# A change to a kernel

A Trainium2 kernel in raw Bass. Each change is traced through the code before it is run; then its result is given, and at the end why.

## The inputs

From the reference program:

~~~python
kernel_name = 'mk_perceiver_d2_seqx_r4_f1c90a'
~~~

The reference program's inputs, by name, type and shape:

~~~text
x: float32 [8, 64, 512]
ctx_1024: float32 [8, 1601, 256]
mask_BxS2_bf1: bool [8, 1601]
L0_xattn_Wq: float32 [512, 512]
L0_xattn_bq: float32 [512]
L0_xattn_Wk: float32 [256, 512]
L0_xattn_bk: float32 [512]
L0_xattn_Wv: float32 [256, 512]
L0_xattn_bv: float32 [512]
L0_xattn_Wkv_dca: float32 [256, 1024]
L0_xattn_bkv_dca: float32 [1024]
L0_xattn_qn_w: float32 [32]
L0_xattn_qn_b: float32 [32]
L0_xattn_kn_w: float32 [32]
L0_xattn_kn_b: float32 [32]
L0_xattn_kn_dca_w: float32 [32]
L0_xattn_kn_dca_b: float32 [32]
L0_xattn_Wo: float32 [512, 512]
L0_xattn_bo: float32 [512]
L0_attn_W_Q: float32 [16, 128, 512]
L0_attn_W_K: float32 [16, 128, 512]
L0_attn_W_V: float32 [16, 128, 512]
L0_attn_W_O: float32 [16, 512, 128]
L0_ffn_gate_w: float32 [8, 512]
L0_ffn_w_up: float32 [1408, 512]
L0_ffn_w_gate: float32 [1408, 512]
L0_ffn_w_down: float32 [512, 1408]
L0_ffn_up_A: float32 [8, 16, 512]
L0_ffn_up_B: float32 [8, 1408, 16]
L0_ffn_gate_A: float32 [8, 16, 512]
L0_ffn_gate_B: float32 [8, 1408, 16]
L0_ffn_down_A: float32 [8, 16, 1408]
L0_ffn_down_B: float32 [8, 512, 16]
L1_xattn_Wq: float32 [512, 2048]
L1_xattn_Wk: float32 [256, 1024]
L1_xattn_Wv: float32 [256, 1024]
L1_xattn_Wo: float32 [2048, 512]
L1_attn_w_qkv: float32 [2560, 512]
L1_attn_w_o: float32 [512, 2048]
L1_ffn_w_up: float32 [1024, 512]
L1_ffn_w_down: float32 [512, 1024]
~~~

## The kernel

This version passes the check below. Parts that the changes do not touch are left out, as marked.

~~~python
from contextlib import ExitStack
import numpy as np
import concourse.bass as bass
import concourse.mybir as mybir
F32 = mybir.dt.float32
F32R = mybir.dt.float32r
BF16 = mybir.dt.bfloat16
U8 = mybir.dt.uint8
U32 = mybir.dt.uint32
ALU = mybir.AluOpType
ACT = mybir.ActivationFunctionType
AX = mybir.AxisListType
P = 128
B, S, D = 8, 64, 512
T = B * S // P
DC = D // P
KEYS, DKV = 1601, 256
CC = DKV // P
BANK = 512
FULL = KEYS // P
BIG = 1.0e30
# ... lines 22 to 32 left out
    def sb(self, name, shape, dt=F32):
        return self.stack.enter_context(self.nc.sbuf_tensor(f"{self.name}_{name}", shape, dt))
    def psum(self):
        return self.stack.enter_context(self.nc.psum_tensor(f"{self.name}_ps", [P, 8, BANK], F32))
    def sem(self, name):
        Stage.held.append(self.nc.alloc_semaphore(f"{self.name}_{name}"))
        return Stage.held[-1]
class Bank:
    def __init__(self, st, ps, index, uses):
        self.at, self.uses = ps[:, index, :], uses
# ... lines 43 to 73 left out
        self.sem, self.n = st.sem(name), 0
# ... lines 75 to 79 left out
    def __init__(self, st, c, ps, banks=(0, 1), transposed=True):
# ... lines 81 to 126 left out
def load_x(nc, c, x):
    with Stage(nc, "load") as st:
        loaded = st.sem("loaded")
        with nc.Block() as block:
            @block.sync
            def _(sp):
                sp.dma_start(c.X[:, :, :], x.rearrange("b s d -> (b s) d").rearrange("(t p) d -> p t d", p=P)
                             ).then_inc(loaded, 16)
                sp.dma_start(c.ident[:, :], c.tables["identity"]).then_inc(loaded, 16)
# ... lines 136 to 148 left out
class SmallSoftmax:
    def __init__(self, st, scale, mask, groups=T, keys=P):
        self.scale, self.mask, self.groups, self.keys = scale, mask, groups, keys
        self.logits = [st.sb(f"logits{i}", [P, groups, keys]) for i in range(2)]
        self.probs = [st.sb(f"probs{i}", [P, groups, keys]) for i in range(2)]
        self.rowmax = st.sb("rowmax", [P, 2, groups])
        self.rowsum = st.sb("rowsum", [P, 2, groups])
        self.scores_ready = st.sem("scores_ready")
        self.masked = st.sem("masked")
        self.max_done = st.sem("max_done")
        self.shifted = st.sem("shifted")
        self.exp_done = st.sem("exp_done")
        self.sum_done = st.sem("sum_done")
        self.inverse_done = st.sem("inverse_done")
        self.probs_ready = st.sem("probs_ready")
        self.probs_flipped = st.sem("probs_flipped")
    def vector_before_exp(self, v, bank, par, n, released=None):
        L = self.logits[par]
        v.wait_ge(self.scores_ready, n + 1)
        v.tensor_tensor(L[:, :, :], bank.rearrange("p (t k) -> p t k", t=self.groups), self.mask, ALU.add
                        ).then_inc(self.masked, 1)
        v.wait_ge(self.masked, n + 3)
        if released is not None:
            v.sem_inc(released, 1)
        v.tensor_reduce(self.rowmax[:, par, :], L[:, :, :], AX.X, ALU.max).then_inc(self.max_done, 1)
        v.wait_ge(self.max_done, n + 1)
        v.tensor_tensor(L[:, :, :], L[:, :, :], spread(self.rowmax[:, par, :], self.keys), ALU.subtract
                        ).then_inc(self.shifted, 1)
    def scalar_exp(self, act, par, n):
        act.wait_ge(self.shifted, n + 1)
        act.wait_ge(self.probs_flipped, n + 1)
        act.activation(self.probs[par][:, :, :], self.logits[par][:, :, :], ACT.Exp, scale=self.scale
                       ).then_inc(self.exp_done, 1)
    def vector_after_exp(self, v, par, n):
        R = self.probs[par]
        v.wait_ge(self.exp_done, n + 1)
        v.tensor_reduce(self.rowsum[:, par, :], R[:, :, :], AX.X, ALU.add).then_inc(self.sum_done, 1)
        v.wait_ge(self.sum_done, n + 1)
        v.reciprocal(self.rowsum[:, par, :], self.rowsum[:, par, :]).then_inc(self.inverse_done, 1)
        v.wait_ge(self.inverse_done, n + 1)
        v.tensor_tensor(R[:, :, :], R[:, :, :], spread(self.rowsum[:, par, :], self.keys), ALU.mult
                        ).then_inc(self.probs_ready, 1)
H0, HD0 = 16, 32
HG0 = H0 // 4
DCA = 16
# ... lines 194 to 213 left out
def cross_attention_0(nc, c, d):
    with Stage(nc, "x0") as st:
        ps = st.psum()
        qT = st.sb("qT", [P, HG0, B * S])
# ... lines 218 to 235 left out
def x0_queries_and_side_keys(nc, c, d, ps, qT, wkv, bk, kn, ctxT, load_context):
    with Stage(nc, "x0a") as st:
# ... lines 238 to 259 left out
        sm = SmallSoftmax(st, SCALE0, mask[:, :].unsqueeze(1).broadcast_to([P, 4 * T, 2 * DCA]), 4 * T, 2 * DCA)
# ... lines 261 to 286 left out
        with nc.Block() as block:
            @block.sync
            def _(sp):
                def load(sem, dst, src):
                    sp.dma_start(dst, src).then_inc(sem, 16)
# ... lines 292 to 301 left out
                for j in range(4):
                    rows = slice(32 * j, 32 * j + 32)
                    for tile, w, bias in ((qn, d["L0_xattn_qn_w"], d["L0_xattn_qn_b"]), (kn, d["L0_xattn_kn_w"], d["L0_xattn_kn_b"]),
                                          (sn, d["L0_xattn_kn_dca_w"], d["L0_xattn_kn_dca_b"])):
                        for i, a in enumerate((w, bias)):
                            sp.dma_start(tile[rows, i:i + 1], a.rearrange("(p a) -> p a", a=1)).then_inc(loaded_m, 16)
                sp.dma_start(mask[:, :], c.tables["side_mask"]).then_inc(loaded_mask, 16)
                load_context(sp, d["ctx_1024"][0])
            @block.gpsimd
            def _(g):
                ln.gpsimd(g)
                for j in range(4):
                    rows = slice(32 * j, 32 * j + 32)
# ... lines 315 to 335 left out
            def _(v):
# ... lines 337 to 359 left out
                def center_weight(s, k):
                    src = wraw[s][:, k, :] if k < CC else braw[:, D * s:D * s + D]
                    dst = (exact[:, k, s, 0, :].rearrange("p (h d) -> p h d", d=HD0) if k < CC
# ... lines 363 to 393 left out
            def _(pe):
                pe.sem_inc(sm.probs_flipped, 2)
                pe.sem_inc(sm.masked, 2)
# ... lines 397 to 438 left out
                def scores(g):
                    pe.wait_ge(sm.masked, g + 1)
# ... lines 441 to 443 left out
                    mm.then_inc(sm.scores_ready, 1)
                def flip(g):
                    pe.wait_ge(sm.probs_ready, g + 1)
# ... lines 447 to 452 left out
                    mm.then_inc(sm.probs_flipped, 1)
# ... lines 454 to 473 left out
            def _(act):
# ... lines 475 to 493 left out
                for j in range(4):
                    rows = slice(32 * j, 32 * j + 32)
                    act.activation(kside[rows, :, :, 32 * j:32 * j + 32],
                                   ps[rows, T % 2, :].rearrange("p (g t n) -> p g t n", g=HG0, t=T), ACT.Identity,
                                   scale=sn[rows, 0:1], bias=sn[rows, 1:2]).then_inc(scaled, 1)
                act.wait_ge(vs_ready, 1)
                for t in range(T):
                    for j in range(4):
                        rows = slice(32 * j, 32 * j + 32)
# ... lines 503 to 506 left out
                def tail(g):
                    act.wait_ge(sm.probs_flipped, g + 3)
# ... lines 509 to 522 left out
def x0_main_attention(nc, c, d, ps, qT, wkv, bk, kn, ctxT, y, load_context, y_loaded, load_output):
    with Stage(nc, "x0b") as st:
# ... lines 525 to 531 left out
        kT = st.sb("kT", [P, 2, KT * P])
        sq = [st.sb(f"sq{g}", [P, 4 * P]) for g in range(2)]
        vn = st.sb("vn", [P, KT, 2, 8 * HD0])
# ... lines 535 to 589 left out
        begun, scored, kept, max_done = st.sem("begun"), st.sem("scored"), st.sem("kept"), st.sem("max_done")
# ... lines 591 to 594 left out
        apart = st.sem("apart")
# ... lines 596 to 607 left out
        with nc.Block() as block:
# ... lines 609 to 615 left out
            def _(pe):
                def make(seq, e):
# ... lines 618 to 621 left out
                    if kind == "Y":
# ... lines 623 to 626 left out
                        pe.sem_inc(apart, 1)
# ... lines 628 to 650 left out
                    if kind == "T":
                        _, half, j = e
                        rows = 32 * chunks[j][1]
                        pe.wait_ge(w_kept, 8 * seq + (4 * half + j + 1))
                        pe.transpose(out[:, 0:rows], wsb[0:rows, :], c.ident[0:rows, 0:rows]).then_inc(w_turned, 1)
# ... lines 656 to 681 left out
                def scores(seq, n, g, r):
                    half, kt, i = n // KT, n % KT, 2 * g + r
                    rows = slice(64 * r, 64 * r + 64)
# ... lines 685 to 687 left out
                def step(part, seq, n):
                    if part == "first" and n == 0:
# ... lines 690 to 692 left out
                        mm.then_inc(begun, 1)
# ... lines 694 to 721 left out
                    if n < TILES:
# ... lines 723 to 725 left out
                        pe.wait_ge(begun, TILES * seq + n + 1)
# ... lines 727 to 732 left out
                        if after:
                            mm.then_inc(begun, 1)
# ... lines 735 to 746 left out
                    if t is not None:
# ... lines 748 to 754 left out
                        if kt == FULL:
                            pe.sem_inc(apart, 1)
                        for h in range(8):
                            g, rows = h // 4, slice(32 * (h % 4), 32 * (h % 4) + 32)
# ... lines 759 to 764 left out
            def _(g_):
                def deviations(seq, half, j):
                    t0, n = chunks[j]
                    whole = n - (t0 + n == KT)
                    g_.wait_ge(w_done, 8 * seq + (4 * half + j + 1))
                    g_.sem_inc(apart, 1)
# ... lines 771 to 776 left out
                def step(part, seq, n):
                    t = lagged(part, n, LAG_SUB)
                    if t is not None and t % KT and not (part == "last" and t >= LATE):
# ... lines 780 to 782 left out
                        if kt == 1:
                            g_.wait_ge(sum_flipped, 2 * seq + t // KT + 1)
                            old = ring[0:m, slot_of(seq, t - 1), :]
                        else:
                            g_.wait_ge(summed, (KT - 1) * (2 * seq + t // KT) + (kt - 1))
                        g_.wait_ge(exp_done, TILES * seq + (t + 1))
                        g_.sem_inc(apart, 1)
                        g_.tensor_tensor(total[half][0:m, :], old, src, ALU.add).then_inc(summed, 1)
# ... lines 791 to 793 left out
                steps(lambda e: deviations(0, e[1], e[2]) if e[0] == "T" else None, step)
            @block.vector
            def _(v):
                v.memset(qbd[:, :, :], 0.0).then_inc(zeroed, 1)
                v.memset(headsum[:, :], 0.0).then_inc(zeroed, 1)
                v.memset(kT[:, :, MAIN0:KT * P], 0.0).then_inc(zeroed, 1)
# ... lines 800 to 838 left out
                def step(part, seq, n):
# ... lines 840 to 897 left out
                    if f is not None:
# ... lines 899 to 901 left out
                        for j in range(4):
                            rows = slice(32 * j, 32 * j + 32)
# ... lines 904 to 908 left out
                        token = (seq if f >= 0 else seq - 1) * S
# ... lines 910 to 915 left out
            def _(act):
                def take(seq, e):
# ... lines 918 to 925 left out
                    if e[0] == "K":
# ... lines 927 to 930 left out
                        act.activation(kT[:, g, k0:k0 + n], src[:, 0:n], ACT.Identity, bias=bias).then_inc(k_done, 1)
# ... lines 932 to 935 left out
                    if e[0] == "W":
                        _, half, j = e
                        rows = 32 * chunks[j][1]
# ... lines 939 to 941 left out
                        act.activation(wsb[0:rows, :], src[0:rows, 0:P], ACT.Copy).then_inc(w_kept, 1)
# ... lines 943 to 956 left out
                for hp in range(2):
                    for bp in range(2):
                        src = ps[64 * bp:64 * bp + 64, M_BANK, 0:16 * T].rearrange("p (t k a) -> p t k a", t=T, a=2)
                        dst = qshift[64 * hp:64 * hp + 64, :].rearrange("p (t a k) -> p t a k", t=T, a=2)
# ... lines 961 to 963 left out
                def place_queries(seq, half):
                    for j in range(4):
                        rows = slice(32 * j, 32 * j + 32)
                        act.activation(qbd[rows, 2 * half:2 * half + 2, S * j:S * j + S],
                                       qT[rows, 2 * half:2 * half + 2, seq * S:seq * S + S], ACT.Identity,
                                       scale=kn[rows, 0:1]).then_inc(q_placed, 1)
# ... lines 970 to 1015 left out
HA, HDA = 16, 128
def self_attention_0(nc, c, d):
    with Stage(nc, "a0") as st:
# ... lines 1019 to 1023 left out
        wvT = [st.sb(f"wvT{u}", [P, DC * P]) for u in range(2)]
        woT = [split_pair(f"woT{u}", [P, D]) for u in range(2)]
        xT = split_pair("xT", [P, DC, B * S])
# ... lines 1027 to 1029 left out
        pT = [st.sb(f"pT{u}", [P, T * P]) for u in range(2)]
        causal = st.sb("causal", [P, P])
        ln = NormTranspose(st, c, ps)
        sm = SmallSoftmax(st, HDA ** -0.5, causal[:, :].unsqueeze(1).broadcast_to([P, T, P]))
# ... lines 1034 to 1081 left out
        with nc.Block() as block:
            @block.sync
            def _(sp):
# ... lines 1085 to 1090 left out
                for u in range(2):
                    load_qkv(u, slice(u, u + 1))
                    load_out(u, slice(u, u + 1))
                    if u == 0:
                        sp.dma_start(causal[:, :], c.tables["causal"]).then_inc(mask_loaded, 16)
# ... lines 1096 to 1105 left out
            def _(pe):
                pe.sem_inc(sm.probs_flipped, 2)
                pe.sem_inc(sm.masked, 2)
# ... lines 1109 to 1115 left out
                def body(part, i, first):
                    for off, op, k in plan(part):
# ... lines 1118 to 1143 left out
                        if op == "S":
# ... lines 1145 to 1150 left out
                            mm.then_inc(sm.scores_ready, 1)
                        if op == "F":
                            pe.wait_ge(sm.probs_ready, h + 1)
# ... lines 1154 to 1174 left out
            def _(act):
# ... lines 1176 to 1180 left out
                def body(part, i, first):
                    for off, op, k in plan(part):
# ... lines 1183 to 1189 left out
                        if op == "W" and k == 2:
                            act.activation(wvT[u][:, :], src, ACT.Copy).then_inc(done, 1)
# ... lines 1192 to 1200 left out
                        if op == "F":
                            act.sem_inc(sm.probs_flipped, 1)
                            act.activation(pT[u][:, :], src, ACT.Copy).then_inc(done, 1)
# ... lines 1204 to 1207 left out
            def _(v):
# ... lines 1209 to 1212 left out
                for t in range(T):
                    v.wait_ge(x_hi, t + 1)
                    rows = slice(t * P, (t + 1) * P)
                    split(v, xT[0][:, :, rows], xT[1][:, :, rows], c.xT[:, :, rows]).then_inc(x_done, 1)
# ... lines 1217 to 1255 left out
def ffn_routing(nc, c, d, ps, cb, mk, a0, ad, bdT):
    with Stage(nc, "fr") as st:
# ... lines 1258 to 1282 left out
        with nc.Block() as block:
            @block.sync
            def _(sp):
                for dst, src in ((gw[:, :], d["L0_ffn_gate_w"]), (pick[:, :, :], c.tables["pick"]), (expert[:, :], c.tables["expert"]),
                                 (an[0][:, :], d["L0_ffn_up_A"].rearrange("e r d -> (e r) d")),
                                 (an[1][:, :], d["L0_ffn_gate_A"].rearrange("e r d -> (e r) d"))):
                    sp.dma_start(dst, src).then_inc(loaded, 16)
# ... lines 1290 to 1390 left out
def ffn_hidden(nc, c, d, ps, cb, mk, a0, ad, bdT):
    with Stage(nc, "fh") as st:
# ... lines 1393 to 1401 left out
        xT = split_pair("xT", [P, DC, B * S])
# ... lines 1403 to 1421 left out
        apart = st.sem("apart")
# ... lines 1423 to 1464 left out
        with nc.Block() as block:
            @block.sync
            def _(sp):
                def load(u, m):
                    rows = bass.ds(m * P, P)
                    for k, w in enumerate((d["L0_ffn_w_up"], d["L0_ffn_w_gate"])):
                        sp.dma_start(wn[u][k][:, :], w[rows, :]).then_inc(loaded[u], 16)
                    sp.dma_start(adn[u][:, :], d["L0_ffn_down_A"][:, :, rows].rearrange("e r h -> (e r) h")).then_inc(loaded[u], 16)
                    for k, w in enumerate((d["L0_ffn_up_B"], d["L0_ffn_gate_B"])):
                        sp.dma_start(bn[u][k][:, :].rearrange("p (e r) -> p e r", e=E),
                                     w[:, rows, :].rearrange("e p r -> p e r")).then_inc(loaded[u], 16)
# ... lines 1476 to 1478 left out
                def reload(u, m):
                    sp.wait_ge(w_done, 3 * m - 3)
                    sp.sem_inc(apart, 1)
                    load(u, m)
                    sp.wait_ge(wd_done, m - 1)
                    sp.sem_inc(apart, 1)
# ... lines 1485 to 1493 left out
            def _(pe):
# ... lines 1495 to 1498 left out
                def body(part, i, first):
                    for off, op, k in plan(part):
                        u, h = (off + 1) % 2, first + off
                        nth = nth_of_parity(part, i, off)
                        if op in "WLD":
# ... lines 1504 to 1508 left out
                            pe.sem_inc(apart, 1)
# ... lines 1510 to 1546 left out
            def _(act):
                for sem in (silu_done, silu_done):
                    act.sem_inc(sem, 1)
                for j in range(DC):
                    act.activation(xT[0][:, j, :], c.xT[:, j, :], ACT.Copy).then_inc(x_hi, 1)
# ... lines 1552 to 1573 left out
            def _(g_):
                def body(part, i, first):
                    for off, op, k in plan(part):
                        u, h = (off + 1) % 2, first + off
                        if op == "G" and k == 1:
                            hi, lo = (a[:, bass.ds(h, 1), :].rearrange("p a n -> p (a n)") for a in mixed)
                            g_.wait_ge(both_done, h + 1)
                            g_.sem_inc(apart, 1)
                            g_.tensor_copy(hi, both[u][:, :]).then_inc(mixed_hi, 1)
                            g_.wait_ge(mixed_hi, h + 1)
                            g_.sem_inc(apart, 1)
                            split(g_, hi, lo, both[u][:, :]).then_inc(mixed_done, 1)
                steps(g_, body)
            @block.vector
            def _(v):
# ... lines 1589 to 1597 left out
                def body(part, i, first):
                    for off, op, k in plan(part):
# ... lines 1600 to 1614 left out
                        if op == "G":
# ... lines 1616 to 1620 left out
                            if k == 1:
                                v.wait_ge(ch_done, 2 * h + 2)
                                if part != "prologue":
                                    v.wait_ge(mixed_done, h)
                                    v.sem_inc(apart, 1)
# ... lines 1626 to 1661 left out
def x1_queries(nc, c, d, ps, qz, wkT, mask8, load_context, mask_loaded):
    with Stage(nc, "x1a") as st:
# ... lines 1664 to 1666 left out
        xT = [st.sb(f"xT{i}", [P, DC, B * S], F32R) for i in ("hi", "lo")]
# ... lines 1668 to 1674 left out
        with nc.Block() as block:
            @block.sync
            def _(sp):
# ... lines 1678 to 1684 left out
                for b in range(B):
                    keys = d["mask_BxS2_bf1"][b:b + 1, :]
                    sp.dma_start(mask8[KT * b:KT * b + FULL, :], keys[:, 0:FULL * P].rearrange("a (t p) -> (a t) p", p=P)
                                 ).then_inc(mask_loaded, 16)
                    sp.dma_start(mask8[KT * b + FULL:KT * b + KT, 0:TAIL1], keys[:, FULL * P:KEYS]).then_inc(mask_loaded, 16)
# ... lines 1690 to 1735 left out
            def _(v):
                ln.vector(v)
                for t in range(T):
                    rows = slice(t * P, (t + 1) * P)
                    v.wait_ge(x_hi, t + 1)
                    split(v, xT[0][:, :, rows], xT[1][:, :, rows], c.xT[:, :, rows]).then_inc(x_done, 1)
# ... lines 1742 to 1744 left out
def x1_attention(nc, c, d, ps, qz, wkT, y, mask8, load_context, y_loaded, mask_loaded):
    with Stage(nc, "x1b") as st:
# ... lines 1747 to 1755 left out
        py = st.sb("py", [P, CC, COLS])
# ... lines 1757 to 1797 left out
        apart = st.sem("apart")
# ... lines 1799 to 1807 left out
        with nc.Block() as block:
# ... lines 1809 to 1817 left out
            def _(pe):
                def make_piece(seq, kind, i, ch, number):
# ... lines 1820 to 1822 left out
                    if kind == "Y":
                        t0, n = QUADS1[i]
                        pe.wait_ge(y_loaded[i], 16 * seq + 16)
                        for t in range(n):
                            m = size(t0 + t)
                            mm = pe.transpose(out[:, t * P:t * P + m], y[0:m, t0 + t, ch * P:(ch + 1) * P],
                                              c.ident[0:m, 0:m])
# ... lines 1830 to 1837 left out
                pe.transpose(ps[:, X_BANK, 0:KT * B], mask_rows[0:KT * B, :], c.ident[0:KT * B, 0:KT * B]
# ... lines 1839 to 1842 left out
                def step(part, seq, par, n):
                    f = half_at(part, n, 14)
                    if f is not None:
                        pe.wait_ge(rowmax_done, 2 * seq + f + 1)
                        if not (part == "first" and f == 0):
                            pe.wait_ge(shifted, TILES * seq + KT * f)
                        for t in range(4):
                            mm = pe.transpose(ps[:, M_BANK, t * P:(t + 1) * P],
                                              rowmax[:, f % 2, t:t + 1].broadcast_to([P, P]), c.ident[:, :])
                        mm.then_inc(max_spread, 1)
                    f = half_at(part, n, 28)
                    if f is not None:
                        pe.wait_ge(summed, (KT - 1) * (2 * seq + f + 1))
                        pe.wait_ge(rowmax_done, 2 * B if part == "last" and f == 1 else 2 * seq + f + 2)
                        for t in range(4):
                            mm = pe.transpose(ps[:, X_BANK, t * P:(t + 1) * P], total[f % 2][:, t * P:(t + 1) * P], c.ident[:, :])
                        mm.then_inc(sum_flipped, 1)
                    f = half_at(part, n, 29)
                    if f is not None:
                        pe.wait_ge(rowsum_done, 3 * (2 * seq + f) + 3)
                        for t in range(4):
                            mm = pe.transpose(ps[:, X_BANK, t * P:(t + 1) * P],
                                              inverse[:, f % 2, t:t + 1].broadcast_to([P, P]), c.ident[:, :])
                        mm.then_inc(sum_spread, 1)
                    if n < TILES:
# ... lines 1868 to 1872 left out
                        if not (part == "first" and n < 2):
# ... lines 1874 to 1880 left out
                    if f is not None:
                        pe.wait_ge(max_done, (KT - 1) * (2 * seq + f + 1))
                        pe.wait_ge(out_done, 2 * seq + f + 1)
                        for t in range(4):
                            mm = pe.transpose(ps[:, X_BANK, t * P:(t + 1) * P], run[f % 2][:, t * P:(t + 1) * P], c.ident[:, :])
                        mm.then_inc(max_flipped, 1)
                    t = lagged(part, n, LAG_PV)
                    if t is not None:
# ... lines 1889 to 1893 left out
                        for ch in range(CC):
                            if kt == 0 and not (part == "first" and t == 0):
# ... lines 1896 to 1905 left out
                    if f is not None:
                        pe.wait_ge(normed, 2 * (2 * seq + f) + 2)
                        if part == "first":
# ... lines 1909 to 1917 left out
            def _(g_):
                def step(part, seq, par, n):
                    t = lagged(part, n, LAG_SUB)
                    if t is not None and t % KT:
# ... lines 1922 to 1924 left out
                        if kt == 1:
                            g_.wait_ge(sum_flipped, 2 * seq + t // KT + 1)
                            old = ring[0:m, key_slot(par, t - 1, LIFE), :]
                        else:
                            g_.wait_ge(summed, (KT - 1) * (2 * seq + t // KT) + (kt - 1))
                        g_.wait_ge(exp_done, TILES * seq + (t + 1))
                        g_.sem_inc(apart, 1)
                        g_.tensor_tensor(total[half][0:m, :], old, src, ALU.add).then_inc(summed, 1)
                    kt = n - SPLIT_FROM
                    if 0 <= kt < KT:
                        m = size(kt)
                        hi, lo = (a[0:m, kt, :] for a in yv)
                        g_.wait_ge(yv_hi, KT * seq + (kt + 1))
                        split(g_, hi, lo, y[0:m, kt, :]).then_inc(yv_done, 1)
                steps(g_, step)
# ... lines 1940 to 2007 left out
            def _(act):
# ... lines 2009 to 2016 left out
                set_keymask(slice(0, KT))
                for number, (kind, i, ch) in enumerate(AHEAD.values()):
                    high_piece(kind, i, ch, number)
                def step(part, seq, par, n):
                    f = half_at(part, n, 30)
                    if f is not None:
                        act.wait_ge(pv_done, TILES * seq + KT * f + KT)
                        if not (part == "first" and f == 0):
# ... lines 2025 to 2031 left out
                    if t is not None:
                        kt = t % KT
                        m = size(kt)
                        if not (part == "first" and t < 4):
# ... lines 2036 to 2065 left out
                    if 0 <= kt < KT:
                        m = size(kt)
                        if part == "first":
# ... lines 2069 to 2074 left out
                    if f is not None:
                        act.wait_ge(out_full, 2 * seq + f + 2)
                        heads = slice(8 * (f % 2), 8 * (f % 2) + 8)
# ... lines 2078 to 2128 left out
HR, KVR, HDR = 32, 4, 64
PAIRSR = HR // KVR // 2
def self_attention_1(nc, c, d, load_after, gpsimd_after, scalar_after):
    with Stage(nc, "a1") as st:
# ... lines 2133 to 2136 left out
        wkvn = [st.sb(f"wkvn{k}", [HDR, D]) for k in range(2)]
        wT = [split_pair(f"wT{u}", [P, DC * P]) for u in range(2)]
        woT = [split_pair(f"woT{u}", [P, D]) for u in range(2)]
        wkT = split_pair("wkT", [P, DC, 2, HDR])
        wvT = st.sb("wvT", [P, DC, HDR])
        xT = split_pair("xT", [P, DC, B * S])
# ... lines 2143 to 2145 left out
        straight = st.sb("straight", [P, B * S])
        crossed = st.sb("crossed", [P, B * S])
        cosine, sine = st.sb("cosine", [P, B * S]), st.sb("sine", [P, B * S])
        turn = st.sb("turn", [P, P])
# ... lines 2150 to 2159 stand in the diff
        x_hi, x_done = st.sem("x_hi"), st.sem("x_done")
        wT_hi, wT_done = st.sem("wT_hi"), st.sem("wT_done")
        wo_hi, wo_done = st.sem("wo_hi"), st.sem("wo_done")
        kv_hi, kv_done = st.sem("kv_hi"), st.sem("kv_done")
        z_hi, z_done = st.sem("z_hi"), st.sem("z_done")
        v_done = st.sem("v_done")
        plain_done = st.sem("plain_done")
        straight_done = st.sem("straight_done")
# ... lines 2168 to 2173 stand in the diff
            return [(off + {"W": 1, "Q": 1, "A": 1, "N": -1, "F": -1, "V": -1, "O": -2}.get(w[0], 0), w[0], int(w[1:] or 0))
                    for w in text.split()]
        HEAD = "N W R1 R0 O F0 F1 G S Q V C"
        INNER = "N W R0 O F0 F1 G S Q V"
# ... lines 2178 to 2220 left out
        with nc.Block() as block:
            @block.sync
            def _(sp):
# ... lines 2224 to 2229 left out
                def load_kv(g):
                    for k in range(2):
                        sp.dma_start(wkvn[k][:, :], w[bass.ds(g * HDR + (HR + KVR * k) * HDR, HDR), :]
                                     ).then_inc(kv_loaded, 16)
                def reload(u, m):
                    sp.wait_ge(wT_done, m - 1)
                    sp.sem_inc(apart, 1)
                    load_query(u, m)
                    sp.wait_ge(wo_done, m - 1)
                    sp.sem_inc(apart, 1)
# ... lines 2240 to 2248 stand in the diff
                with sp.Fori(0, KVR - 1) as g:
                    sp.wait_ge(kv_done, 2 * g + 2)
                    sp.sem_inc(apart, 1)
# ... lines 2252 to 2254 left out
                for j in range(2):
                    reload(j, PAIRS - 2 + j)
                load_after(sp)
# ... lines 2258 to 2264 stand in the diff
                            continue
                        n = rotation_no(part, i, off, k)
                        src = plain[2 if k else off % 2]
                        g_.wait_ge(plain_done, n + 1)
                        g_.wait_ge(rotated, n + 1)
                        g_.sem_inc(apart, 1)
                        g_.tensor_tensor(straight[:, :], src[:, :], cosine[:, :], ALU.mult).then_inc(straight_done, 1)
                steps(g_, body)
                gpsimd_after(g_)
            @block.tensor
            def _(pe):
                pe.sem_inc(sm.probs_flipped, 2)
                pe.sem_inc(sm.masked, 2)
                ln.tensor(pe)
# ... lines 2279 to 2285 stand in the diff
                def body(part, i, first):
                    for off, op, k in plan(part):
                        u, m, g = off % 2, first + off, head_no(part, i, off)
                        nth = (PAIRSR // 2 * i if part != "prologue" else -2) + (1 + off // 2)
                        outs = [wait_free(pe, part, i, name) for name in fills(off, op, k)]
                        if outs:
                            out, done = outs[0]
                        if op == "W":
                            pe.wait_ge(wn_loaded[u], 16 * nth + 16)
                            pe.sem_inc(apart, 1)
                            for j in range(DC):
                                mm = pe.transpose(out[:, j * P:(j + 1) * P], wn[u][:, j * P:(j + 1) * P], c.ident[:, :])
                            mm.then_inc(done, 1)
                        if op == "G":
                            pe.wait_ge(won_loaded[u], 16 * nth + 16)
                            pe.sem_inc(apart, 1)
                            for j in range(DC):
                                mm = pe.transpose(out[:, j * P:(j + 1) * P], won[u][:, j, :], c.ident[:, :])
                            mm.then_inc(done, 1)
                        if op == "A":
                            if k == 0:
                                pe.wait_ge(kv_loaded, 32 * g + 32)
                            pe.sem_inc(apart, 1)
                            for j in range(DC):
                                mm = pe.transpose(out[:, j * HDR:(j + 1) * HDR], wkvn[k][:, j * P:(j + 1) * P],
                                                  c.ident[0:HDR, 0:HDR])
                            mm.then_inc(done, 1)
                        if op in "BQ":
# ... lines 2314 to 2319 left out
                            for j in range(DC):
                                mm = matmul3(pe, out, [a[:, j, :] for a in w], [a[:, j, :] for a in xT],
                                             start=(j == 0), stop=(j == DC - 1))
                            mm.then_inc(done, 1)
# ... lines 2324 to 2333 stand in the diff
                            pe.matmul(out, turn[:, :], plain[2 if k else u][:, :], start=True, stop=True).then_inc(done, 1)
                        if op == "S":
                            pe.wait_ge(rotated, rotation_no(part, i, off, 0) + 2)
                            for _out, early in outs:
                                pe.sem_inc(early, 1)
# ... lines 2339 to 2365 stand in the diff
                            final = part == "last" and off == 1
                            for t in range(T):
                                mm = matmul3(pe, ps[:, 4 + t, :], [a[:, t * P:(t + 1) * P] for a in zT[u]],
                                             [a[:, :] for a in woT[u]], start=False, stop=final, skip_group_check=True)
# ... lines 2370 to 2373 left out
            def _(act):
                ln.scalar(act)
                for t in range(T):
                    act.wait_ge(ln.xT_done, t + 1)
                    act.activation(xT[0][:, :, t * P:(t + 1) * P], c.xT[:, :, t * P:(t + 1) * P], ACT.Copy
                                   ).then_inc(x_hi, 1)
                def body(part, i, first):
                    for off, op, k in plan(part):
                        u, m, g = off % 2, first + off, head_no(part, i, off)
                        if op in "NOR":
                            continue
                        if op == "S":
                            for half in range(2):
                                sm.scalar_exp(act, half, 2 * m + half)
# ... lines 2388 to 2393 left out
                        if op == "A":
                            both = src[:, 0:DC * HDR].rearrange("p (j n) -> p j n", n=HDR)
# ... lines 2396 to 2398 left out
                            else:
                                act.activation(wvT[:, :, :], both, ACT.Copy).then_inc(done, 1)
# ... lines 2401 to 2403 left out
                            act.sem_inc(plain_done, 1)
                        if op == "C":
                            act.activation(vn[:, :], src[:, 0:T * HDR], ACT.Copy).then_inc(done, 1)
                            wait_copied(act, part, i, (off, op, k))
# ... lines 2408 to 2414 stand in the diff
                scalar_after(act)
            @block.vector
            def _(v):
                for sem in (*free, rotated):
                    v.sem_inc(sem, 1)
                v.memset(zeros[:, :].bitcast(F32), 0.0).then_inc(zeroed, 1)
                ln.vector(v)
                for t in range(T):
# ... lines 2423 to 2429 stand in the diff
                        if op in "WGV":
                            src, done = wait_full(v, part, i, (off, op, k))
                            hi_done, lo_done, (hi, lo) = {"W": (wT_hi, wT_done, wT[u]), "G": (wo_hi, wo_done, woT[u]),
                                                          "V": (z_hi, z_done, zT[u])}[op]
# ... lines 2434 to 2437 left out
                        if op == "A":
                            if k == 0:
                                src, done = wait_full(v, part, i, (off, op, k))
                                v.wait_ge(kv_hi, 2 * g + 2)
                                both = src[:, 0:DC * HDR].rearrange("p (j n) -> p j n", n=HDR)
# ... lines 2443 to 2446 left out
                        if op == "R":
# ... lines 2448 to 2450 left out
                            v.tensor_tensor(crossed[:, :], src, sine[:, :], ALU.mult).then_inc(done, 1)
                            wait_copied(v, part, i, (off, op, k))
                            v.wait_ge(straight_done, n + 1)
                            v.tensor_tensor((kT if k else qT[u])[:, :], straight[:, :], crossed[:, :], ALU.add
                                            ).then_inc(rotated, 1)
# ... lines 2456 to 2462 stand in the diff
                steps(v, body)
                for t in range(T):
                    v.wait_ge(projected, t + 1)
# ... lines 2466 to 2470 left out
def self_attention_1_and_ffn(nc, c, d):
    with Stage(nc, "fw") as st:
# ... lines 2473 to 2479 left out
        def load(sp):
            sp.dma_start(hada[:, :], c.tables["hadamard"]).then_inc(hada_loaded, 16)
# ... lines 2482 to 2501 left out
def ternary_ffn(nc, c, d, wn, signed, wsum, loaded, signs_done, sums_done, low):
    with Stage(nc, "tf") as st:
# ... lines 2504 to 2509 left out
        half = st.sb("half", [P, 2, 2])
        xT = [st.sb(f"xT{i}", [P, DC, B * S], F32R) for i in ("hi", "lo")]
# ... lines 2512 to 2533 left out
        with nc.Block() as block:
            @block.gpsimd
            def _(g):
                ln.gpsimd(g)
                for t in range(T):
                    rows = slice(t * P, (t + 1) * P)
                    g.wait_ge(x_hi, t + 1)
                    split(g, xT[0][:, :, rows], xT[1][:, :, rows], c.xT[:, :, rows]).then_inc(x_done, 1)
            @block.tensor
            def _(pe):
# ... lines 2544 to 2554 left out
                def transform(n):
                    t, down = items[n]
                    if down:
                        for o in range(2):
# ... lines 2559 to 2561 left out
                            for j in range(4):
                                m = 4 * o + j
                                mm = pe.transpose(ps[:, o, j * P:(j + 1) * P], h[t % 2][:, m * P:(m + 1) * P], c.ident[:, :])
                            mm.then_inc(h_flipped, 1)
                        x2 = hT
                    else:
                        pe.wait_ge(x_done, t + 1)
                        x2 = [a[:, :, t * P:(t + 1) * P] for a in xT]
# ... lines 2570 to 2580 left out
                def multiply(n):
# ... lines 2582 to 2585 left out
                    for j in range(chunks):
                        at = (j // 4) * 1024 + (j % 4) * P
                        mm = pe.transpose(out[:, at:at + P], xq[n % 2][:, j * P:(j + 1) * P], identb[:, :])
# ... lines 2589 to 2620 left out
            def _(act):
                def copy_weights(k):
                    for m in range(8):
# ... lines 2624 to 2626 left out
                        dst = wT[0][:, :, m * P:(m + 1) * P] if k == 0 else wT[1][:, m, :].rearrange("p (j n) -> p j n", n=P)
                        act.activation(dst, src, ACT.Copy).then_inc(w_free, 1)
# ... lines 2629 to 2655 left out
                for t in range(T):
                    act.wait_ge(ln.flipped, t + 1)
                    act.activation(c.xT[:, :, t * P:(t + 1) * P],
                                   ps[:, ln.banks[t % 2], :].rearrange("p (k n) -> p k n", k=DC), ACT.Copy).then_inc(ln.xT_done, 1)
                    act.wait_ge(ln.xT_done, t + 1)
                    act.activation(xT[0][:, :, t * P:(t + 1) * P], c.xT[:, :, t * P:(t + 1) * P], ACT.Copy).then_inc(x_hi, 1)
# ... lines 2662 to 2672 left out
            def _(v):
# ... lines 2674 to 2715 left out
                v.tensor_copy(identb[:, :], c.ident[:, :]).then_inc(constants_ready, 1)
# ... lines 2717 to 2730 left out
def constants():
# ... lines 2732 to 2734 left out
    causal = np.where(same & (q[None, :] <= q[:, None]), 0.0, -BIG).astype(np.float32)
# ... lines 2736 to 2739 left out
    n = np.arange(HDR // 2, dtype=np.float32)
    angle = (np.arange(S, dtype=np.float32)[None, :] / (np.float32(10000.0) ** (2 * n / HDR))[:, None]).astype(np.float32)
    rotary = lambda f: np.ascontiguousarray(np.tile(f(angle).astype(np.float32), (P // n.size, B)))
    turn = np.zeros((P, P), np.float32)
    for m in range(P):
        first = m % HDR < HDR // 2
        turn[m + HDR // 2 if first else m - HDR // 2, m] = -1.0 if first else 1.0
# ... lines 2747 to 2749 left out
    return {"cosine": rotary(np.cos), "sine": rotary(np.sin), "turn": turn, "hadamard": hadamard, "causal": causal, "pick": pick, "expert": expert, "identity": np.eye(P, dtype=np.float32), "side_mask": side}
class Chip:
    def __init__(self, sb, tables):
        self.X = sb("X", [P, T, D])
        self.xn = sb("xn", [P, T, D])
        self.xT = sb("xT", [P, DC, B * S])
        self.ident = sb("ident", [P, P])
        self.minus_half = sb("minus_half", [P, 16])
        self.tables = tables
def program(nc, d, tables, out, layers):
    with ExitStack() as stack:
        c = Chip(lambda name, shape: stack.enter_context(nc.sbuf_tensor(name, shape, F32)), tables)
# ... lines 2762 to 2788 left out
~~~

## The check

Each version is built for the chip and then run in the instruction-level simulator with its race detector on. The run must end, and the outputs must be finite and agree with the reference within bounds. A version can fail by a data race, a semaphore race, a deadlock, NaN or inf, wrong values, a read of memory that it has not written, or a refusal by the build. The simulator fills memory that was never written with NaN and refuses most reads of bytes that still belong to an earlier tile.

## Change 1, to the kernel above

~~~diff
--- before.py
+++ after.py
@@ -2150,10 +2150,10 @@
         qT = [st.sb(f"qT{i}", [P, B * S]) for i in range(2)]
         kT = st.sb("kT", [P, B * S])
         vn = st.sb("vn", [P, T * HDR])
-        pT = [st.sb(f"pT{u}", [P, T * P]) for u in range(2)]
-        causal = st.sb("causal", [P, P])
+        pT = [st.sb(f"pT{u}", [P, T * S]) for u in range(2)]
+        causal = st.sb("causal", [P, S])
         ln = NormTranspose(st, c, ps)
-        sm = SmallSoftmax(st, HDR ** -0.5, causal[:, :].unsqueeze(1).broadcast_to([P, T, P]))
+        sm = SmallSoftmax(st, HDR ** -0.5, causal[:, :].unsqueeze(1).broadcast_to([P, T, S]), keys=S)
         wn_loaded = [st.sem(f"wn_loaded{u}") for u in range(2)]
         won_loaded = [st.sem(f"won_loaded{u}") for u in range(2)]
         kv_loaded, tables_loaded, zeroed = st.sem("kv_loaded"), st.sem("tables_loaded"), st.sem("zeroed")
@@ -2168,6 +2168,7 @@
         rotated = st.sem("rotated")
         apart = st.sem("apart")
         projected = st.sem("projected")
+        begun = st.sem("begun")
         full = [st.sem(f"full{i}") for i in range(4)]
         free = [st.sem(f"free{i}") for i in range(4)]
         def window(off, text):
@@ -2240,9 +2241,11 @@
                     load_out(u, m)
                 load_kv(0)
                 load_query(0, 0)
-                for dst, src in ((turn, c.tables["turn"]), (cosine, c.tables["cosine"]), (sine, c.tables["sine"]),
-                                 (causal, c.tables["causal"])):
+                for dst, src in ((turn, c.tables["turn"]), (cosine, c.tables["cosine"]), (sine, c.tables["sine"])):
                     sp.dma_start(dst[:, :], src).then_inc(tables_loaded, 16)
+                for b in range(2):
+                    sp.dma_start(causal[S * b:S * b + S, :], c.tables["causal"][S * b:S * b + S, S * b:S * b + S]
+                                 ).then_inc(tables_loaded, 16)
                 load_query(1, 1)
                 load_out(0, 0)
                 load_out(1, 1)
@@ -2258,7 +2261,7 @@
             @block.gpsimd
             def _(g_):
                 ln.gpsimd(g_)
-                g_.wait_ge(tables_loaded, 64)
+                g_.wait_ge(tables_loaded, 80)
                 def body(part, i, first):
                     for off, op, k in plan(part):
                         if op != "R":
@@ -2279,7 +2282,7 @@
                 pe.wait_ge(ln.xT_done, T)
                 pe.wait_ge(x_done, T)
                 pe.wait_ge(zeroed, 1)
-                pe.wait_ge(tables_loaded, 64)
+                pe.wait_ge(tables_loaded, 80)
                 for t in range(T):
                     pe.matmul(ps[:, 4 + t, :], zeros[:, :], xT[0][:, 0, :], start=True, stop=False,
                               skip_group_check=True)
@@ -2324,10 +2327,13 @@
                         if op == "C":
                             pe.wait_ge(kv_done, 2 * g + 2)
                             pe.sem_inc(apart, 1)
-                            for t in range(T):
+                            for n in range(T):
                                 for j in range(DC):
-                                    mm = pe.matmul(out[:, t * HDR:(t + 1) * HDR], c.xT[:, j, t * P:(t + 1) * P],
-                                                   wvT[:, j, :], start=(j == 0), stop=(j == DC - 1))
+                                    for r in range(2):
+                                        token = (4 * (n // 2) + 2 * r + n % 2) * S
+                                        mm = pe.matmul(out[r * S:r * S + S, n * HDR:(n + 1) * HDR],
+                                                       c.xT[:, j, token:token + S], wvT[:, j, :],
+                                                       start=(j == 0), stop=(j == DC - 1))
                             mm.then_inc(done, 1)
                         if op == "R":
                             pe.wait_ge(plain_done, rotation_no(part, i, off, k) + 1)
@@ -2339,27 +2345,37 @@
                             for t in range(T):
                                 for half in range(2):
                                     rows = slice(HDR * half, HDR * half + HDR)
-                                    mm = pe.matmul(outs[half][0][:, t * P:(t + 1) * P], qT[u][rows, t * P:(t + 1) * P],
-                                                   kT[rows, t * P:(t + 1) * P], start=True, stop=True)
+                                    for b in range(2):
+                                        at = slice(t * P + b * S, t * P + b * S + S)
+                                        mm = pe.matmul(outs[half][0][b * S:b * S + S, t * S:(t + 1) * S],
+                                                       qT[u][rows, at], kT[rows, at], start=True, stop=True)
                                     if t == T - 1:
                                         mm.then_inc(sm.scores_ready, 1)
                         if op == "F":
                             pe.wait_ge(sm.probs_ready, 2 * m + k + 1)
                             pe.sem_inc(apart, 1)
-                            for t in range(T):
-                                mm = pe.transpose(out[:, t * P:(t + 1) * P], sm.probs[k][:, t, :], c.ident[:, :])
+                            pairs = sm.probs[k][:, :, :].rearrange("p t k -> p (t k)")
+                            for s in range(T // 2):
+                                mm = pe.transpose(out[:, s * P:(s + 1) * P], pairs[:, s * P:(s + 1) * P], c.ident[:, :])
                             mm.then_inc(done, 1)
                         if op == "V":
                             for half in range(2):
                                 wait_copied(pe, part, i, (off, "F", half))
                             pe.wait_ge(v_done, g + 1)
                             pe.sem_inc(apart, 1)
-                            for t in range(T):
-                                for half in range(2):
-                                    mm = pe.matmul(out[HDR * half:HDR * half + HDR, t * P:(t + 1) * P],
-                                                   vn[:, t * HDR:(t + 1) * HDR], pT[half][:, t * P:(t + 1) * P],
-                                                   start=True, stop=True)
-                            mm.then_inc(done, 1)
+                            for r in range(2):
+                                if r:
+                                    pe.wait_ge(begun, m + 1)
+                                    pe.sem_inc(apart, 1)
+                                keys = slice(r * S, r * S + S)
+                                for n in range(T):
+                                    s, b = n // 2, n % 2
+                                    at = slice((2 * s + r) * P + b * S, (2 * s + r) * P + b * S + S)
+                                    for half in range(2):
+                                        mm = pe.matmul(out[HDR * half:HDR * half + HDR, at],
+                                                       vn[keys, n * HDR:(n + 1) * HDR],
+                                                       pT[half][keys, n * S:(n + 1) * S], start=True, stop=True)
+                                mm.then_inc(done if r else begun, 1)
                         if op == "O":
                             pe.wait_ge(z_done, m + 1)
                             pe.wait_ge(wo_done, m + 1)
@@ -2408,7 +2424,7 @@
                             act.sem_inc(v_done, 1)
                         if op == "F":
                             act.sem_inc(sm.probs_flipped, 1)
-                            act.activation(pT[k][:, :], src, ACT.Copy).then_inc(done, 1)
+                            act.activation(pT[k][:, :], src[:, 0:T * S], ACT.Copy).then_inc(done, 1)
                         if op == "V":
                             act.activation(zT[u][0][:, :], src, ACT.Copy).then_inc(z_hi, 1)
                 steps(act, body)
@@ -2423,7 +2439,7 @@
                     v.wait_ge(x_hi, t + 1)
                     rows = slice(t * P, (t + 1) * P)
                     split(v, xT[0][:, :, rows], xT[1][:, :, rows], c.xT[:, :, rows]).then_inc(x_done, 1)
-                v.wait_ge(tables_loaded, 64)
+                v.wait_ge(tables_loaded, 80)
                 def body(part, i, first):
                     for off, op, k in plan(part):
                         u, m, g = off % 2, first + off, head_no(part, i, off)
@@ -2456,7 +2472,7 @@
                         if op == "S":
                             for half in range(2):
                                 src, done = wait_full(v, part, i, (off, op, half))
-                                sm.vector_before_exp(v, src, half, 2 * m + half, released=done)
+                                sm.vector_before_exp(v, src[:, 0:T * S], half, 2 * m + half, released=done)
                         if op == "N":
                             for half in range(2):
                                 sm.vector_after_exp(v, half, 2 * m + half)
~~~

### Trace

1. Hunks in order.
 - Buffers: `pT[u]` goes from [128, 512] to [128, T\*S] = [128, 256]. `causal` goes to [128, 64]. `sm` becomes groups 4, keys 64.
 - A new semaphore `begun`.
 - Loads: `causal` comes in two [64, 64] DMAs on `tables_loaded`.
 - Waits on `tables_loaded` go from 64 to 80 on gpsimd, tensor and vector.
 - C: V projection written per sequence into `out[r*S:r*S+S, n*HDR:...]`.
 - S: scores per 64-token sequence, [64, 64] blocks.
 - F: two transposes instead of four.
 - V: two passes over row halves r, with `begun` between them.
 - Scalar F copy reads `src[:, 0:T*S]`. Vector S passes `src[:, 0:T*S]`.

2. `tables_loaded` count. `turn`, `cosine` and `sine` give 48, and the two `causal` pieces give 32, total 80. Could any reader pass early? The printed waits, `g_.wait_ge(tables_loaded, 80)`, `pe.wait_ge(tables_loaded, 80)` and `v.wait_ge(tables_loaded, 80)`, all need the full sum, so a mix of partial completions cannot meet them. The Trainium skill's DMA page warns about intermediate values of a shared semaphore; the full total avoids that. Vector is the reader of `causal`, and its wait covers both pieces.

3. Mask contents. The table is 0 where `same & (q[None,:] <= q[:,None])`, else -1e30. Block b=0 is rows 0-63, columns 0-63; b=1 is rows 64-127, columns 64-127. Both are diagonal blocks, and partition b\*64+q gets the causal row of query q over 64 keys. All 128 partitions and 64 columns are written. `unsqueeze(1).broadcast_to([P, T, S])` has the shape of `logits` [128, 4, 64].

4. Scores. For t=0, b=0: `at` = 0:64, output partitions 0-63, columns 0:64. For t=1, b=1: `at` = 192:256, partitions 64-127, columns 64:128. For t=3, b=1: `at` = 448:512, columns 192:256. So partition b\*64+q, group t holds sequence 2t+b. Columns 0:256 on 128 partitions are complete, exactly what `src[:, 0:T*S]` reads.
 Do different row tiles share a bank? `rows` is 0:64 for half 0 and 64:128 for half 1, and these go to `outs[0]` and `outs[1]`, which are separate bank entries. The two b blocks use different column tiles of one row tile, allowed in one bank. Each matmul is start and stop, so a cleared bit costs nothing. `mm.then_inc(sm.scores_ready, 1)` sits on the b=1 matmul of t=3, the last of that half; matmuls complete in program order by the tensor-engine page of the Trainium skill.

5. Softmax. `bank.rearrange("p (t k) -> p t k", t=4)` on 256 columns gives k=64. `spread(..., self.keys)` takes 64. `rowmax` and `rowsum` stay [128, 2, 4]. The handshake with `masked` and `probs_flipped` is not altered; two increments per pair remain.

6. F. `pairs` is [128, 256]. For s=0, the input columns are groups 0 and 1; the transpose puts group r, key k at partition r\*64+k, and query b\*64+q at column s\*128+b\*64+q. The sequence is 2(2s+r)+b = 4s+2r+b. Output columns 0:256 are written; the scalar engine copies `src[:, 0:T*S]`, and `pT[k]` is 256 wide. No stale column is read.

7. C. n=0: tokens of sequences 0 (r=0) and 2 (r=1). n=1: 1 and 3. n=3: 4+0+1=5 and 7. In general 4(n//2)+2r+n%2, which with s=n//2, b=n%2 equals step 6's number. `c.xT[:, j, token:token+S]` reaches at most 7\*64+64 = 512, in range. Output covers partitions 0-127 and columns 0:256, which `vn` copies whole.
 Question: do the two interleaved accumulation groups clear each other? Order is j=0 r=0 start, j=0 r=1 start, j=1 r=0, and so on. r=0 writes quadrants 0 and 1, r=1 writes 2 and 3. The PSUM page of the Trainium skill makes the zero region bank by quadrants written, so groups in different quadrants are independent. At n=1, the start clears bits over finished columns only; their data stays. Whether the group check (the one `skip_group_check` bypasses) works per quadrant is not printed; the hardware rule is met.

8. V arithmetic. For n=1, r=1: s=0, b=1, `at` = 1\*128+64 = 192:256, sequence 3. Operands: `vn[64:128, 64:128]` is sequence 3, and `pT[half][64:128, 64:128]` is s=0, b=1, r=1, sequence 3. For n=3, r=1: `at` = 3\*128+64 = 448:512, sequence 7; `vn` and `pT` columns 192:256, also 7. Over r and n all 512 columns are written on both half ranges, so the full-bank readers into `zT` see written data. Contraction is over the 64 keys on matching partitions, starting at 0 or 64, both legal tile rows; outputs start at 0 or 64.

9. V row-tile conflict. r=0 uses array rows 0-63 and r=1 rows 64-127, both into one bank. Two row tiles of one tiling mode writing one bank and quadrant at once collide. Is there a wait? `mm.then_inc(done if r else begun, 1)` raises `begun` from the last r=0 matmul, an engine-attached completion, and `pe.wait_ge(begun, m + 1)` precedes the first r=1 matmul. Matmuls complete in order, so all eight r=0 writes are finished.
 Values: m=0 waits 1 after one increment; m=7 waits 8 after eight; the last pair, m=15, waits 16. V raises it once per m, and m in V is the same index used by F's `2 * m + k + 1`. The increment stands earlier in the same queue, so there is no cycle, and no other engine raises it.

10. `done` for V is raised once, at the end of r=1, as before once per V. Scalar and vector therefore cannot read the bank between the passes.

11. Overwrites. Next F copies into `pT[k]` only after a later PE transpose signals, which follows V's r=1 in PE order. C copies into `vn` likewise after PE's later C matmuls, and `C` follows `V` in the printed `HEAD` string. Reads by r=1 are thus complete. The bank's former users are gated by `wait_free`, whose body is left out but whose call is unchanged.

12. Names. `begun` in stage a1 is distinct from x0b's by prefix. Loop names `n`, `r`, `s`, `b` and `token` shadow nothing printed in the tensor body that is later used. `nth` is separate. Whether one more semaphore fits cannot be totalled, since allocations are left out. SBUF use shrinks.

13. Weighing. The riskiest access is V's second row half into the bank that the first half has just written; `pe.wait_ge(begun, m + 1)` closes it. The sequence numbering in C, F and V agrees, and the semaphore totals agree. What remains is the unseen group check over C's interleaved groups, where the quadrant rule supports acceptance. The forecast is a pass.

Verdict before the run: it passes the check (chance of passing: 86 in 100).

### Result

The version passed the check. It also gave the right result on a Trainium2 chip.

## Why change 1 passed

A near version deadlocked:

~~~text
DeadlockException: Deadlock detected!
simulate(): machine quiescent with 30 timeline(s) still parked — deadlock:
  core 0 I-23133: parked on SemWait { wait: SyncWait { sync_type: semaphore, id: 132, ant_name: Some("a1_wo_done"), wait_mode: sem_ge_reg, wait_value: None, wait_reg: Some("SP_tmp_23107") }, receive_overhead_ns: 0 }
  core 0 I-23215: parked on SemWait { wait: SyncWait { sync_type: semaphore, id: 138, ant_name: Some("a1_plain_done"), wait_mode: sem_ge_imm, wait_value: Some(3), wait_reg: None }, receive_overhead_ns: 8 }
[cut]
~~~

From that version to this one:

~~~diff
--- before.py
+++ after.py
@@ -2331,7 +2331,7 @@
                                 for j in range(DC):
                                     for r in range(2):
-                                        first = (4 * (n // 2) + 2 * r + n % 2) * S
+                                        token = (4 * (n // 2) + 2 * r + n % 2) * S
                                         mm = pe.matmul(out[r * S:r * S + S, n * HDR:(n + 1) * HDR],
-                                                       c.xT[:, j, first:first + S], wvT[:, j, :],
+                                                       c.xT[:, j, token:token + S], wvT[:, j, :],
                                                        start=(j == 0), stop=(j == DC - 1))
                             mm.then_inc(done, 1)
~~~

The easiest place to break is a name, not a bank. The tensor body is `def body(part, i, first)`, and every operation recomputes `m` as `first + off`. Op C needs a token offset, and `token = (4 * (n // 2) + 2 * r + n % 2) * S` holds it in a name that nothing else printed in that body uses, so `first` stays the first pair's index.

The near version stored that offset in `first`. Its last value, at n=3 and r=1, is (4 + 2 + 1)\*64 = 448. Every operation after C in that call of `body` then takes `m` as 448 + off. `pe.wait_ge(z_done, m + 1)`, `pe.wait_ge(wo_done, m + 1)`, `pe.wait_ge(sm.probs_ready, 2 * m + k + 1)` and `pe.wait_ge(begun, m + 1)` would ask for counts in the hundreds, against 16 pairs.

The message names parked waits on `a1_wo_done` and on `a1_plain_done` for 3. These are likely downstream: the tensor queue stops, so what feeds those two semaphores stops too. The visible part of the message shows no wait value in the hundreds, and it does not name the engine parked on `a1_plain_done`, a semaphore that both the tensor and the gpsimd code wait on.

The deciding rule comes from the code, as Python rebinding in the generator. The row-half change in V also holds, by `pe.wait_ge(begun, m + 1)`; removing that wait is not run.

The trace in hindsight. The forecast was right. Step 12 is the one that touches the deciding point: it lists `token` among names that "shadow nothing printed in the tensor body that is later used", which is true. It never mentions `first` or that `m` is rebuilt from it after C, so the closest risk was closed without being spelled out. Step 9 relies on `m` being the pair index and closes the row-tile risk properly. Step 4's separate banks and step 11's `wait_free` rest on left-out lines. Step 7's doubt about the group check over C's interleaved groups is settled by the simulator run passing; the correct result on the chip agrees with the quadrant rule for those groups.

To carry over. When a change adds a local variable inside a function that generates instructions, check it against the function's parameters and against every later expression in the same call that derives a wait value from them.
